# A change to a kernel

A Trainium2 kernel in raw Bass. Each change is traced through the code before it is run; then its result is given, and at the end why.

## The inputs

The reference program's inputs, by name, type and shape:

~~~text
x: float32 [8, 512, 288]
cond_1152: float32 [8, 288]
L0_cond_P: float32 [288, 64]
L0_cond_W: float32 [2016, 288]
L0_cond_b: float32 [2016]
L1_cond_w_adaln: float32 [288, 1728]
L1_cond_b_adaln: float32 [1728]
L1_cond_w_qkv: float32 [288, 864]
L1_cond_b_qkv: float32 [864]
L1_cond_w_proj: float32 [288, 288]
L1_cond_b_proj: float32 [288]
L1_cond_w_gate: float32 [288, 4]
L1_cond_w1: float32 [4, 288, 1152]
L1_cond_b1: float32 [4, 1152]
L1_cond_w2: float32 [4, 1152, 288]
L1_cond_b2: float32 [4, 288]
~~~

## The kernel

This version passes the check below. Parts that the changes do not touch are left out, as marked.

~~~python
from contextlib import ExitStack
import concourse.bass as bass
from concourse import mybir
F32 = mybir.dt.float32
F32R = mybir.dt.float32r
BF16 = mybir.dt.bfloat16
ALU = mybir.AluOpType
ACT = mybir.ActivationFunctionType
AX = mybir.AxisListType
NB, T, C = 8, 512, 288
NT = T // 128
D = 64
CH = 96
NCH = C // CH
NH = 16
HD = C // NH
# ... lines 17 to 23 left out
NE = 4
# ... lines 25 to 28 left out
VW = 20
# ... lines 30 to 38 left out
def build(nc, x, condT, P, WT, bU, w_adaln, b_adaln, w_qkv, b_qkv, w_proj, b_proj, w_gate, w1, b1T, w2, b2, out):
# ... lines 40 to 43 left out
    qk_d = nc.dram_tensor("qk_scratch", (2 * NH, NPART, HD, T), BF16).ap()
    xn_d = nc.dram_tensor("xn_scratch", (NB, 128, 5, T), F32).ap()
    with ExitStack() as ctx:
        def sb(name, shape, dt=F32, c=ctx):
            return c.enter_context(nc.sbuf_tensor(name, shape, dt))
        def sem(name):
            return ctx.enter_context(nc.semaphore(name))
        R = [ctx.enter_context(nc.psum_tensor(f"ringR{k}", [128, 512], F32)) for k in range(2)]
        ST = [ctx.enter_context(nc.psum_tensor(f"ringS{k}", [128, 2, 512], F32)) for k in range(2)]
        OB = [ctx.enter_context(nc.psum_tensor(f"bankO{k}", [128, 512], F32)) for k in range(2)]
        bank = [R[0][:], R[1][:], ST[0][:, 0], ST[0][:, 1], ST[1][:, 0], ST[1][:, 1], OB[0][:], OB[1][:]]
        ident = sb("ident", [128, 128])
# ... lines 56 to 60 left out
        ab = ctx.enter_context(ExitStack())
        wqh = sb("wqh", [128, 3, 3 * C], F32R, ab)
        wql = sb("wql", [128, 2, 3 * C], F32R, ab)
        wp = sb("wp", [CH, NCH, C], F32, ab)
        wgh = sb("wgh", [128, 3, NE], F32R, ab)
        wgl = sb("wgl", [128, 2, NE], F32R, ab)
        b2s = sb("b2s", [NE, C], F32, ab)
# ... lines 68 to 120 left out
        Qs = sb("Qs", [128, NH, T], BF16, ab)
        Ks = sb("Ks", [128, NH, T], BF16, ab)
        PT = sb("PT", [128, 2, NT, T], F32, ab)
        Va = sb("Va", [128, NT, NH, VW], F32, ab)
# ... lines 125 to 130 stand in the diff
        rstd = sb("rstd", [128, 2, NT], F32, ab)
        xh = sb("xh", [128, NT, XW], F32, ab)
        F = sb("F", [128, 3, T], F32, ab)
        Hh = sb("Hh", [128, 3, T], F32R, ab)
        Hl = sb("Hl", [128, 2, T], F32R, ab)
        Nh = sb("Nh", [128, 3, T], F32R, ab)
        Nl = sb("Nl", [128, 2, T], F32R, ab)
        QF = sb("QF", [128, 2, T], F32, ab)
        prt = sb("prt", [128, 2, NPART, T], BF16, ab)
        mx = sb("mx", [128, NT, NH // NT, NT], F32, ab)
# ... lines 141 to 149 stand in the diff
        modn = sb("modn", [128, 12], F32, ab)
        yt = sb("yt", [128, 2, C], F32, ab)
        lg = sb("lg", [128, NT, NE], F32, ab)
        k1 = sb("k1", [128, NT, NE], F32, ab)
        k2 = sb("k2", [128, NT, NE], F32, ab)
# ... lines 155 to 161 stand in the diff
        w1h = sb("w1h", [128, HT, 3, 128], F32R)
        w1l = sb("w1l", [128, HT, 2, 128], F32R)
        w2h = sb("w2h", [128, HT, C], F32R)
        w2l = sb("w2l", [128, HT, C], F32R)
        b1s = sb("b1s", [128, NE * HT])
        xn = sb("xn", [128, 2, 5, T], F32R)
        gc = sb("gc", [128, 2, C])
        GF = sb("GF", [128, 3, T])
        Gh = sb("Gh", [128, 3, T], F32R)
        Gl = sb("Gl", [128, 3, T], F32R)
# ... lines 172 to 174 left out
 lr_ready p_sq sq_ready rotm p_rot rot_ready rot_out
 qrE qrD sigma upd a0 V_ready XT_ready p_Y Y_ready p_X p_U U_ready
# ... lines 177 to 183 stand in the diff
        S = {n: sem(n) for n in names}
        qin = [sem(f"qk_in_quad{k}") for k in range(4)]
# ... lines 186 to 193 left out
        block = ctx.enter_context(nc.Block())
        def fixed(i, n):
# ... lines 196 to 201 stand in the diff
            return (R[0][:], R[1][:], OB[0][:], OB[1][:])[t]
        def wait_apart(engine, sem, value):
            engine.wait_ge(sem, value)
            engine.sem_inc(S["apart"], 1)
        def bc(ap, shape):
            return ap.to_broadcast(shape)
        @block.sync
        def _(sp):
# ... lines 210 to 230 left out
            sp.dma_start(wp[:], w_proj.rearrange("(t p) n -> p t n", p=CH)).then_inc(S["ld_misc"], 16)
            sp.dma_start(b2s[:], b2).then_inc(S["ld_misc"], 16)
            for m in range(MT):
                sp.dma_start(bqk[0:MROWS[m], m:m + 1],
                             b_qkv[m * HP * HD:m * HP * HD + MROWS[m]].rearrange("(p o) -> p o", o=1)).then_inc(S["ld_misc"], 16)
# ... lines 236 to 256 left out
            def load_front(i):
                if not (isinstance(i, int) and i == 0):
                    wait_apart(sp, S["xrot"], i * NT)
# ... lines 260 to 262 left out
                sp.dma_start(xin[:], x[i].rearrange("(t p) c -> p t c", p=128)).then_inc(S["ld_x"], 16)
                sp.dma_start(rot[:], rot_d[i]).then_inc(S["ld_rot"], 16)
# ... lines 265 to 271 stand in the diff
            def store_parts(i):
                for m in range(MT):
                    wait_apart(sp, S["qkl"], i * MT + m + 1)
                    n = MROWS[m] // HD
                    for p in range(NPART):
                        sp.dma_start(qk_d[m * HP:m * HP + n, p], prt[0:MROWS[m], m % 2, p, :]).then_inc(parts_out[m % 2], 16)
            def load_quad(i, q):
# ... lines 279 to 281 left out
                if not (isinstance(i, int) and i == 0):
                    wait_apart(sp, S["st_ps"], (i - 1) * 32 + 8 * q + 8)
                h = 4 * q
                for stack, base, groups in ((Ks, NH, ((0, 3, 0), (3, 2, 0), (5, 1, 0))), (Qs, 0, None)):
                    if groups:
                        for g, n, p in groups:
                            src = qk_d[base + h:base + h + 4, p:p + n].rearrange("h p d t -> (p d) h t")
                            sp.dma_start(stack[g * HD:(g + n) * HD, h:h + 4, :], src).then_inc(qin[q], 16)
                    else:
                        for g, p in enumerate((0, 0, 0, 1, 1, 2)):
                            src = qk_d[base + h:base + h + 4, p].rearrange("h d t -> d h t")
                            sp.dma_start(stack[g * HD:(g + 1) * HD, h:h + 4, :], src).then_inc(qin[q], 16)
            def load_max(i, q):
                wait_apart(sp, S["mT_sb"], i * 4 + q + 1)
                sp.dma_start(Qs[KROWS:KROWS + NPART, 4 * q:4 * q + 4, :], mTs[:, q % 2, :]).then_inc(m_in[q % 2], 16)
            def store_xn(i):
                sp.wait_ge(S["nHi"], i * 4 + 4)
                wait_apart(sp, S["nLo"], i * 2 + 2)
                sp.dma_start(xn_d[i, :, 0:2, :], Nh[:, 0:2, :].bitcast(F32)).then_inc(S["xn_out"], 16)
# ... lines 301 to 311 stand in the diff
                    load_quad(i, 2)
# ... lines 313 to 335 stand in the diff
            sp.dma_start(b1s[:], b1T).then_inc(S["ld_b1"], 16)
            def load_expert(e):
# ... lines 338 to 375 left out
        def _(pool):
# ... lines 377 to 417 left out
            pool.tensor_tensor(dg[:], bc(ident[0:NB, 0:NB].unsqueeze(2), [NB, NB, NSQ + 1]),
                               bc(fs[:].unsqueeze(1), [NB, NB, NSQ + 1]), ALU.mult).then_inc(S["expm_pool"], 1)
# ... lines 420 to 422 left out
            for t in range(NSQ):
# ... lines 424 to 432 left out
                pool.tensor_tensor(L[:], RR[:], bc(fsb[:, :, t:t + 1], [D, NB, D]), ALU.mult).then_inc(S["pch"], 1)
                pool.tensor_tensor(LT[:], RT[:], bc(fsb[:, :, t:t + 1], [D, NB, D]), ALU.mult).then_inc(S["pch"], 1)
# ... lines 435 to 440 left out
            pool.tensor_tensor(RT[:], RT[:], bc(ident[0:D, 0:D].unsqueeze(1), [D, NB, D]), ALU.subtract).then_inc(S["rotm"], 1)
# ... lines 442 to 444 left out
                pool.wait_ge(gate_out[k], 16 * NB // 2)
            pool.wait_ge(S["p_rot"], NB)
# ... lines 447 to 452 stand in the diff
                wait_apart(pool, chain_sem, i + 1)
                pool.tensor_tensor(rstd[:, k], ve[:, k], nhalf[:], ALU.pow).then_inc(out_sem, 1)
            def split_front(i):
                for c in range(3):
                    rows = 128 if c < 2 else STACK
                    wait_apart(pool, S["hF"], i * 3 + c + 1)
                    if c == 0 and not fixed(i, 0):
                        wait_apart(pool, S["v_ps"], i * NT)
# ... lines 461 to 464 left out
            def last_parts(i):
                for m in range(MT):
                    pool.wait_ge(S["qkm"], i * MT + m + 1)
                    pool.tensor_tensor(prt[0:MROWS[m], m % 2, 2, :], QF[0:MROWS[m], m % 2, :],
                                       prt[0:MROWS[m], m % 2, 1, :], ALU.subtract).then_inc(S["qkl"], 1)
            def split_tail(i):
                for c in range(3):
                    rows = 128 if c < 2 else STACK
                    wait_apart(pool, S["nF"], i * 3 + c + 1)
                    if c == 0 and not fixed(i, 0):
                        pool.wait_ge(S["xn_out"], i * 48)
                        wait_apart(pool, S["gl_ps"], i)
                    pool.tensor_copy(Nh[0:rows, c, :], F[0:rows, c, :]).then_inc(S["nHi"], 1)
# ... lines 478 to 498 stand in the diff
            eps_pow(NB - 1, 1, S["mvn"], S["rstd_n"], S["var_eps2"])
# ... lines 500 to 524 left out
        def _(act):
            act.wait_ge(S["ld_cond"], 16)
            act.activation(eT[:], cT[:], ACT.Exp, scale=-1.0).then_inc(S["e_silu"], 1)
            def side(k):
                if k == 2:
                    act.wait_ge(S["p_mods"], 1)
                    for s in range(4):
                        for c, rows in ((slice(0, 2), 128), (slice(2, 3), STACK)):
                            n = c.stop - c.start
                            src = bank[2][0:rows, s * 24 + c.start * 8:s * 24 + c.stop * 8].rearrange("p (c b) -> p c b", b=NB)
                            dst = modt[0:rows, :, 3 * s + c.start:3 * s + c.stop].rearrange("p b c -> p c b")
# ... lines 536 to 595 left out
            def z_out(i):
                act.wait_ge(S["z_ps"], i + 1)
                act.activation(zT[:], R[1][0:D, :], ACT.Copy).then_inc(S["z_sb"], 1)
            def hT_out(i, nosplit=False):
                act.wait_ge(S["ld_modf"], i * 16 + 16)
                for c in range(3):
                    rows = 128 if c < 2 else STACK
                    act.wait_ge(S["hT_ps"], i * 3 + c + 1)
                    if c == 0 and not fixed(i, 0):
                        act.wait_ge(S["hHi"], i * 4)
                        act.wait_ge(S["hLo"], i * 2)
                        if not fixed(i, 1):
                            act.wait_ge(S["nHi"], (i - 2) * 4)
                            act.wait_ge(S["nLo"], (i - 2) * 2)
                    act.activation(F[0:rows, c, :], R[c % 2][0:rows, :], ACT.Identity, scale=modf[0:rows, 3 + c:4 + c],
                                   bias=modf[0:rows, c:c + 1]).then_inc(S["hF"], 1)
            def qk_out(i):
                for m in range(MT):
                    rows = MROWS[m]
                    act.wait_ge(S["qk_ps"], i * MT + m + 1)
                    if m >= 2:
                        act.wait_ge(S["qkl"], i * MT + (m - 1))
                        act.wait_ge(parts_out[m % 2], parts_stored(i, m - 2))
                    elif not fixed(i, 0):
                        act.wait_ge(S["qkl"], i * MT)
                        act.wait_ge(parts_out[m % 2], parts_stored(i - 1, 4 - m % 2))
                    src = R[(m + 1) % 2][0:rows, :]
                    act.activation(QF[0:rows, m % 2, :], src, ACT.Identity, bias=bqk[0:rows, m:m + 1]).then_inc(S["qkF"], 1)
                    act.activation(prt[0:rows, m % 2, 0, :], src, ACT.Identity, bias=bqk[0:rows, m:m + 1])\
                        .then_inc(S["qkh"], 1)
            def mT_out(i, q):
                act.wait_ge(S["mT_ps"], i * 4 + q + 1)
                if q >= 2 or not fixed(i, 0):
                    act.wait_ge(m_in[q % 2], (i * 2 + q // 2) * 16)
                act.activation(mTs[:, q % 2, :], R[0][0:48, 0:64].bitcast(BF16), ACT.Copy).then_inc(S["mT_sb"], 1)
            def exps(i, h):
# ... lines 632 to 644 stand in the diff
                    rows = 128 if c < 2 else STACK
# ... lines 646 to 652 left out
                    act.activation(F[0:rows, c, :], R[c % 2][0:rows, :], ACT.Identity,
                                   scale=modn[0:rows, 9 + c:10 + c], bias=modn[0:rows, 6 + c:7 + c]).then_inc(S["nF"], 1)
            def gate_exp(i):
                act.wait_ge(S["top"], i + 1)
# ... lines 657 to 686 stand in the diff
            z_out(0)
# ... lines 688 to 699 stand in the diff
            cwT_out(NB - 1)
# ... lines 701 to 703 left out
            def gelus(e, g, later):
                for t in range(HT):
# ... lines 706 to 715 left out
                    act.activation(Gh[:, t % 3, :], GF[:, t % 3, :], ACT.Copy).then_inc(S["ghi"], 1)
# ... lines 717 to 723 left out
        def _(v):
# ... lines 725 to 810 left out
            link(v.reciprocal(dd[:, 1:2], dd[:, 0:1]))
            link(v.tensor_scalar(dd[:, 2:3], dd[:, 1:2], -2.0, None, ALU.mult))
            link(v.tensor_scalar(dd[:, 3:4], dd[:, 1:2], 2.0, None, ALU.mult))
            v.scalar_tensor_tensor(XX[:, 0, :], R[0][0:D, 0:D], dd[:, 2:3], striu[:], ALU.mult, ALU.mult)\
# ... lines 815 to 821 left out
            pu = bank[6][0:CH, 0:NCH * D].rearrange("p (t d) -> p t d", t=NCH)
            v.tensor_scalar(U[:, 1:NCH, :], pu[:, 1:NCH, :], -1.0, None, ALU.mult).then_inc(S["U_ready"], 1)
            v.scalar_tensor_tensor(U[:, 0, :], pu[:, 0, :], -1.0, ident[0:CH, 0:D], ALU.mult, ALU.add).then_inc(S["U_ready"], 1)
            v.tensor_scalar(UT[:, D:C], bank[7][0:D, D:C], -1.0, None, ALU.mult).then_inc(S["U_ready"], 1)
# ... lines 826 to 832 stand in the diff
                    v.wait_ge(S["delta_ps"], i * NT + t + 1)
                    v.tensor_tensor(X2[:, i, t, :], R[t % 2][:, 0:C], xin[:, t, :], ALU.add).then_inc(S["xrot"], 1)
                    wait_apart(v, S["xrot"], i * NT + t + 1)
                    v.bn_stats(st6[:, 0, t, :], X2[:, i, t, :]).then_inc(S["bst"], 1)
                for t in range(NT):
                    wait_apart(v, S["bst"], i * NT + t + 1)
                    v.bn_aggr(mv[:, 0, t, :], st6[:, 0, t, :]).then_inc(S["mvf"], 1)
            def normalise(i, k, ready, done):
                v.wait_ge(ready, i + 1)
                for t in range(NT):
# ... lines 843 to 845 left out
                    v.tensor_scalar(xh[:, t, 256:XW].rearrange("p (r n) -> p r n", r=3),
                                    bc(last.unsqueeze(1), [128, 3, 32]), mv[:, k, t, 0:1], rstd[:, k, t:t + 1],
                                    ALU.subtract, ALU.mult).then_inc(done, 1)
            def norm_front(i):
                if not fixed(i, 0):
                    v.wait_ge(S["hT_ps"], i * 3)
                    if not fixed(i, 1):
                        v.wait_ge(S["nT_ps"], (i - 2) * 3)
                normalise(i, 0, S["rstd_f"], S["xh_f1"])
            def h_lo(i):
                if not (isinstance(i, int) and i == 0):
                    v.wait_ge(S["v_ps"], i * NT)
# ... lines 858 to 860 left out
            def qk_parts(i):
                for m in range(MT):
                    rows, s = MROWS[m], m % 2
                    v.wait_ge(S["qkF"], i * MT + m + 1)
                    v.wait_ge(S["qkh"], i * MT + m + 1)
                    v.tensor_tensor(QF[0:rows, s, :], QF[0:rows, s, :], prt[0:rows, s, 0, :], ALU.subtract)\
                        .then_inc(S["qkr"], 1)
# ... lines 868 to 874 stand in the diff
                                    bv[:].rearrange("p (h d) -> p h d", h=NH), ALU.add).then_inc(S["v_sb"], 1)
            def maxima(i, h):
                q, s = h // 4, h % 4
                for t in range(NT):
                    v.wait_ge(S["s_ps"], i * 64 + (4 * h + t + 1))
                    v.tensor_reduce(mx[:, q, s, t:t + 1], R[t % 2][:], AX.X, ALU.max, negate=True).then_inc(S["smax"], 1)
            def max_parts(i, q):
                v.wait_ge(S["smax"], i * 64 + 16 * (q + 1))
                if q:
                    v.wait_ge(S["mT_ps"], i * 4 + q)
                else:
                    v.wait_ge(S["mT_ps"], i * 4)
                m = mx[:, q].rearrange("p h t -> p (h t)")
                first = i * 16 + 4 * q
                v.tensor_copy(mp[:, 0, :], m).then_inc(S["mparts"], 1)
                v.wait_ge(S["mparts"], first + 1)
                v.tensor_tensor(mr[:], m, mp[:, 0, :], ALU.subtract).then_inc(S["mparts"], 1)
                v.wait_ge(S["mparts"], first + 2)
# ... lines 893 to 908 stand in the diff
                    v.wait_ge(S["proj_ps"], i * NT + t + 1)
                    v.tensor_tensor(yt[:, t % 2, :], R[t % 2][:, 0:C], bp[:], ALU.add).then_inc(S["yg"], 1)
                    v.wait_ge(S["yg"], i * 8 + 2 * t + 1)
                    v.tensor_tensor(yt[:, t % 2, :], yt[:, t % 2, :], gat[:, 0, :], ALU.mult).then_inc(S["yg"], 1)
                    v.wait_ge(S["yg"], i * 8 + 2 * t + 2)
                    v.tensor_tensor(X2[:, i, t, :], X2[:, i, t, :], yt[:, t % 2, :], ALU.add).then_inc(S["x2_1"], 1)
                    wait_apart(v, S["x2_1"], i * NT + t + 1)
                    v.bn_stats(st6[:, 1, t, :], X2[:, i, t, :]).then_inc(S["bst2"], 1)
                for t in range(NT):
                    wait_apart(v, S["bst2"], i * NT + t + 1)
                    v.bn_aggr(mv[:, 1, t, :], st6[:, 1, t, :]).then_inc(S["mvn"], 1)
            def norm_tail(i):
                v.wait_ge(S["nT_ps"], i * 3)
                fronts = i + 3 if not isinstance(i, int) else min(i + 3, NB)
                v.wait_ge(S["hT_ps"], fronts * 3)
                normalise(i, 1, S["rstd_n"], S["xh_n"])
# ... lines 925 to 943 left out
            def top2(i):
                step, n = seq(i, NLG)
                v.wait_ge(S["gl_ps"], i + 1)
                step(v.tensor_copy(lg[:], R[0][:, 0:NT * NE].rearrange("p (t e) -> p t e", t=NT)))
                step(v.tensor_reduce(m12[:, 0, :], lg[:], AX.X, ALU.max))
                step(v.tensor_tensor(l2[:], lg[:], bc(m12[:, 0, :].unsqueeze(2), [128, NT, NE]), ALU.is_equal))
                first_of(step, k1, l2)
                step(v.scalar_tensor_tensor(l2[:], k1[:], -3.0e38, lg[:], ALU.mult, ALU.add))
                step(v.tensor_reduce(m12[:, 1, :], l2[:], AX.X, ALU.max))
                step(v.tensor_tensor(l2[:], l2[:], bc(m12[:, 1, :].unsqueeze(2), [128, NT, NE]), ALU.is_equal))
                first_of(step, k2, l2)
                v.tensor_tensor(m12[:, 2, :], m12[:, 1, :], m12[:, 0, :], ALU.subtract).then_inc(S["top"], 1)
                assert n[0] == NLG
            def weights(i):
                v.wait_ge(S["g_exp"], i + 1)
                w = S["cw_ready"]
                v.tensor_scalar(m12[:, 0, :], m12[:, 3, :], 1.0, None, ALU.add).then_inc(w, 1)
                v.wait_ge(w, i * 6 + 1)
                v.reciprocal(m12[:, 1, :], m12[:, 0, :]).then_inc(w, 1)
                v.wait_ge(w, i * 6 + 2)
                v.tensor_tensor(k2[:], k2[:], bc(m12[:, 3, :].unsqueeze(2), [128, NT, NE]), ALU.mult).then_inc(w, 1)
                v.wait_ge(w, i * 6 + 3)
                v.tensor_tensor(k1[:], k1[:], k2[:], ALU.add).then_inc(w, 1)
                v.wait_ge(w, i * 6 + 4)
                v.tensor_tensor(cw[:, i], k1[:], bc(m12[:, 1, :].unsqueeze(2), [128, NT, NE]), ALU.mult).then_inc(w, 1)
                v.tensor_tensor(lg[:], k1[:], bc(m12[:, 1, :].unsqueeze(2), [128, NT, NE]), ALU.mult).then_inc(w, 1)
            def b2_add(i):
                for t in range(NT):
                    v.wait_ge(S["b2_ps"], i * NT + t + 1)
# ... lines 973 to 1021 stand in the diff
            top2(NB - 1)
            weights(NB - 1)
            b2_add(NB - 1)
# ... lines 1025 to 1054 left out
        def _(pe):
            mm = pe.matmul
            def side(k):
                if k == 2:
                    pe.wait_ge(S["ld_wad"], 16 * 26)
                    pe.wait_ge(S["s_silu"], 3)
                    for s, sec in enumerate((0, 1, 3, 4)):
                        for c in range(3):
                            rows = 128 if c < 2 else STACK
                            dst = bank[2][0:rows, s * 24 + c * 8:s * 24 + c * 8 + 8]
# ... lines 1065 to 1198 left out
            def f_xT(i):
                pe.wait_ge(S["ld_x"], i * 16 + 16)
                transposed(i, xin, CH, S["xT_ps"], S["xT_sb"])
            def f_z(i):
                pe.wait_ge(S["xT_sb"], i * 3 + 3)
                r = ring(1, S["z_sb"], i + 1)
                for c in range(NCH):
                    last = mm(r[0:D, :], U[:, c, :], xT[:, c, :], start=(c == 0), stop=(c == NCH - 1))
                last.then_inc(S["z_ps"], 1)
            def f_delta(i):
                pe.wait_ge(S["z_sb"], i + 1)
                pe.wait_ge(S["ld_rot"], i * 16 + 16)
                for t in range(NT):
                    r = ring(t, S["xrot"], i * NT + t + 1)
                    mm(r[:, 0:C], zT[:, t * 128:(t + 1) * 128], rot[:], start=True, stop=True).then_inc(S["delta_ps"], 1)
            def f_hT(i):
                pe.wait_ge(S["xh_f1"], i * 8 + 8)
                transposed(i, xh, 128, S["hT_ps"], S["hF"])
            def f_qk(i):
                pe.wait_ge(S["hHi"], i * 4 + 4)
                pe.wait_ge(S["hLo"], i * 2 + 2)
                for m in range(MT):
# ... lines 1221 to 1223 left out
                    split_mm(r[0:rows, :],
                             (lambda c: wqh[0:128 if c < 2 else STACK, c, cols], lambda c: wql[:, c, cols]),
                             (lambda c: Hh[0:128 if c < 2 else STACK, c, :], lambda c: Hl[:, c, :]), 512)\
                        .then_inc(S["qk_ps"], 1)
            def m_v(i):
                for t in range(NT):
                    tok = slice(t * 128, (t + 1) * 128)
                    r = ring(t, S["v_sb"], i * NT + t + 1)
                    split_mm(r[:, 0:C],
                             (lambda c: Hh[0:128 if c < 2 else STACK, c, tok], lambda c: Hl[:, c, tok]),
                             (lambda c: wqh[0:128 if c < 2 else STACK, c, 2 * C:3 * C], lambda c: wql[:, c, 2 * C:3 * C]), C)\
                        .then_inc(S["v_ps"], 1)
            def m_scores(i, h, t):
                r = ring(t, S["smax"], i * 64 + (4 * h + t + 1))
                mm(r[:], Qs[0:KROWS, h, t * 128:(t + 1) * 128], Ks[0:KROWS, h, :], start=True, stop=True)\
                    .then_inc(S["s_ps"], 1)
            def m_shifted(i, h, k):
                if h % 4 == 0 and k == 0:
                    pe.wait_ge(m_in[h // 4 % 2], (i * 2 + (h // 8 + 1)) * 16)
                if h or not fixed(i, 0):
                    pe.wait_ge(S["expd"], i * 32 + (2 * h - 1 + k))
                for n in range(2):
                    kt = 2 * k + n
# ... lines 1247 to 1266 stand in the diff
                pe.sem_inc(S["apart"], 1)
# ... lines 1268 to 1281 stand in the diff
                transposed(i, xh, 128, S["nT_ps"], S["nF"])
            def t_gate(i):
                pe.wait_ge(S["nHi"], i * 4 + 4)
                pe.wait_ge(S["nLo"], i * 2 + 2)
                r = ring(0, S["lgc"], i * 20 + 1)
                for t in range(NT):
                    tok = slice(t * 128, (t + 1) * 128)
                    last = split_mm(r[:, t * NE:(t + 1) * NE],
                                    (lambda c: Nh[0:128 if c < 2 else STACK, c, tok], lambda c: Nl[:, c, tok]),
                                    (lambda c: wgh[0:128 if c < 2 else STACK, c, :], lambda c: wgl[:, c, :]), NE)
                last.then_inc(S["gl_ps"], 1)
            def t_cwT(i):
                pe.wait_ge(S["cw_ready"], i * 6 + 6)
                r = ring(0, S["cwT_sb"], i + 1)
                for t in range(NT):
                    last = pe.transpose(r[0:NE, t * 128:(t + 1) * 128], lg[:, t, :], ident[:])
                last.then_inc(S["cwT_ps"], 1)
            def t_b2(i):
# ... lines 1300 to 1351 stand in the diff
            f_z(0)
            f_delta(0)
            f_hT(0)
# ... lines 1355 to 1371 stand in the diff
            t_gate(NB - 1)
            t_cwT(NB - 1)
            t_b2(NB - 1)
            pe.wait_ge(S["x2_2"], NB * NT)
            def group(e, pair, u, later):
# ... lines 1377 to 1386 left out
                def combine(t):
# ... lines 1388 to 1390 left out
                    for m in range(NT):
                        tok = slice(m * 128, (m + 1) * 128)
                        dst = m2_bank(m)[:, 0:C]
# ... lines 1394 to 1435 left out
~~~

## The check

Each version is built for the chip and then run in the instruction-level simulator with its race detector on. The run must end, and the outputs must be finite and agree with the reference within bounds. A version can fail by a data race, a semaphore race, a deadlock, NaN or inf, wrong values, a read of memory that it has not written, or a refusal by the build. The simulator fills memory that was never written with NaN and refuses most reads of bytes that still belong to an earlier tile.

## Change 1, to the kernel above

~~~diff
--- before.py
+++ after.py
@@ -125,6 +125,7 @@
         xin = sb("xin", [128, NT, C], F32, ab)
         xT = sb("xT", [CH, NCH, T], F32, ab)
         zT = sb("zT", [D, T], F32, ab)
+        oTh = sb("oTh", [VW, T], F32, ab)
         st6 = sb("st6", [128, 2, NT, 6], F32, ab)
         mv = sb("mv", [128, 2, NT, 2], F32, ab)
         ve = sb("ve", [128, 2, NT], F32, ab)
@@ -141,9 +142,8 @@
         mr = sb("mr", [128, 16], F32, ab)
         mp = sb("mp", [128, NPART, 16], BF16, ab)
         mTs = sb("mTs", [48, 2, 128], BF16, ab)
-        rec = sb("rec", [128, 2, NT, NT], F32, ab)
+        rec = sb("rec", [128, 2, NT, 2], F32, ab)
         o = sb("o", [128, NT, C], F32, ab)
-        oT = sb("oT", [CH, NCH, T], F32, ab)
         gat = sb("gat", [128, 2, C], F32, ab)
         rot = sb("rot", [D, C], F32, ab)
         modf = sb("modf", [128, 12], F32, ab)
@@ -155,7 +155,6 @@
         us = sb("us", [128, NT, NE], F32, ab)
         l2 = sb("l2", [128, NT, NE], F32, ab)
         m12 = sb("m12", [128, 4, NT], F32, ab)
-        cwT = sb("cwT", [NE, T], F32, ab)
         ab.close()
         wr = sb("wr", [128, HT, 3, 128], F32)
         vr = sb("vr", [128, HT, C], F32)
@@ -177,7 +176,7 @@
  wq_split dch pch
  kones vones ld_x ld_rot ld_modf ld_modn ld_gat
  xT_ps xT_sb z_ps z_sb delta_ps xrot bst mvf var_eps rstd_f xh_f1 hT_ps hF hHi hLo
- qk_ps qkF qkh qkr qkm qkl v_ps v_sb s_ps smax mparts mT_ps mT_sb st_ps expd av_ps orec o_sb oT_ps oT_sb proj_ps yg x2_1
+ qk_ps qkF qkh qkr qkm qkl v_ps v_sb s_ps smax mparts mT_ps mT_sb st_ps expd av_ps avT tok_ps orec o_sb oT_ps oT_sb proj_ps yg x2_1
  bst2 mvn var_eps2 rstd_n xh_n nT_ps nF nHi nLo xn_out
  gl_ps lgc top g_exp cw_ready cwT_ps cwT_sb b2_ps b2g x2_2
  ld_b1 w_free w_hi w_lo m1_ps gelu ghi glo m2_ps eg acc apart""".split()
@@ -196,6 +195,7 @@
             return isinstance(i, int) and i == n
         def parts_stored(i, m):
             return (i * (3 - m % 2) + (m // 2 + 1)) * NPART * 16
+        tok = [OB[1][:, 256 * k:256 * k + NT * 2 * VW].rearrange("p (t s d) -> p t s d", t=NT, s=2) for k in range(2)]
         def m1_bank(t):
             return (ST[0][:, 0, :], ST[0][:, 1, :], ST[1][:, 0, :])[t % 3]
         def m2_bank(t):
@@ -265,7 +265,7 @@
                 sp.dma_start(modf[:], mod_d[i]).then_inc(S["ld_modf"], 16)
             def load_tail(i):
                 if not (isinstance(i, int) and i == 0):
-                    sp.wait_ge(S["nF"], i * 3)
+                    wait_apart(sp, S["nF"], i * 3)
                     wait_apart(sp, S["b2g"], i * NT)
                 sp.dma_start(modn[:], mod_d[i]).then_inc(S["ld_modn"], 16)
                 sp.dma_start(gat[:], gate_d[i].partition_broadcast(128)).then_inc(S["ld_gat"], 16)
@@ -301,11 +301,10 @@
                 sp.dma_start(xn_d[i, :, 2:4, :], Nl[:].bitcast(F32)).then_inc(S["xn_out"], 16)
                 sp.dma_start(xn_d[i, 0:STACK, 4, :], Nh[0:STACK, 2, :].bitcast(F32)).then_inc(S["xn_out"], 16)
             load_front(0)
-            load_tail(0)
             store_parts(0)
             for q in range(4):
                 load_quad(0, q)
-            def sequence(i, first=False, last=False):
+            def sequence(i, first=False, second=False, last=False):
                 if not last:
                     load_front(i + 1)
                 if not first:
@@ -313,23 +312,23 @@
                 load_max(i, 0)
                 if not first:
                     load_quad(i, 3)
+                    load_tail(i - 1)
                 load_max(i, 1)
                 load_max(i, 2)
                 if not last:
                     store_parts(i + 1)
                     load_quad(i + 1, 0)
-                if not first:
-                    store_xn(i - 1)
                 load_max(i, 3)
                 if not last:
                     load_quad(i + 1, 1)
                 if not first:
-                    load_tail(i)
+                    store_xn(i - 1)
             sequence(0, first=True)
-            sequence(1)
+            sequence(1, second=True)
             with sp.Fori(2, NB - 1) as i:
                 sequence(i)
             sequence(NB - 1, last=True)
+            load_tail(NB - 1)
             store_xn(NB - 1)
             sp.wait_ge(S["xn_out"], NB * 48)
             sp.wait_ge(S["x2_2"], NB * NT)
@@ -447,6 +446,8 @@
             pool.memset(Ks[96:128], 1.0).then_inc(S["kones"], 1)
             pool.wait_ge(S["kones"], 1)
             pool.memset(Va[:, :, :, HD:HD + 1], 1.0).then_inc(S["vones"], 1)
+            pool.wait_ge(S["vones"], 1)
+            pool.memset(Va[:, :, :, HD + 1:VW], 0.0).then_inc(S["vones"], 1)
             def eps_pow(i, k, mean_sem, out_sem, chain_sem):
                 wait_apart(pool, mean_sem, i * NT + NT)
                 pool.tensor_scalar(ve[:, k], mv[:, k, :, 1], 1.0, 1e-6, ALU.mult, ALU.add).then_inc(chain_sem, 1)
@@ -478,21 +479,19 @@
                 pool.wait_ge(S["nHi"], i * 4 + 3)
                 pool.tensor_tensor(Nh[32:64, 2, :], F[32:64, 2, :], Nh[32:64, 2, :].bitcast(F32), ALU.subtract)\
                     .then_inc(S["nHi"], 1)
-            def sequence(i, first=False, last=False):
+            def sequence(i, first=False, second=False, last=False):
                 if not last:
                     eps_pow(i + 1, 0, S["mvf"], S["rstd_f"], S["var_eps"])
-                if not first:
-                    eps_pow(i - 1, 1, S["mvn"], S["rstd_n"], S["var_eps2"])
-                if not last:
                     split_front(i + 1)
                     last_parts(i + 1)
                 if not first:
+                    eps_pow(i - 1, 1, S["mvn"], S["rstd_n"], S["var_eps2"])
                     split_tail(i - 1)
             eps_pow(0, 0, S["mvf"], S["rstd_f"], S["var_eps"])
             split_front(0)
             last_parts(0)
             sequence(0, first=True)
-            sequence(1)
+            sequence(1, second=True)
             with pool.Fori(2, NB - 1) as i:
                 sequence(i)
             sequence(NB - 1, last=True)
@@ -632,13 +631,18 @@
                 for k in range(2):
                     act.wait_ge(S["st_ps"], i * 32 + (2 * h + k + 1))
                     if h >= 2 or not fixed(i, 0):
-                        act.wait_ge(S["av_ps"], i * NH + (h - 1))
+                        act.wait_ge(S["av_ps"], i * 32 + (2 * (h - 2) + k + 1))
                     act.activation(PT[:, h % 2, 2 * k:2 * k + 2, :], ST[k][:], ACT.Exp, scale=SCALE)\
                         .then_inc(S["expd"], 1)
+            def av_out(i, h):
+                act.wait_ge(S["av_ps"], i * 32 + (2 * h + 2))
+                if h or not fixed(i, 0):
+                    act.wait_ge(S["tok_ps"], i * NH + h)
+                act.activation(oTh[:], OB[0][0:VW, :], ACT.Copy).then_inc(S["avT"], 1)
             def oT_out(i):
                 for c in range(NCH):
                     act.wait_ge(S["oT_ps"], i * 3 + c + 1)
-                    act.activation(oT[:, c, :], R[c % 2][0:CH, :], ACT.Copy).then_inc(S["oT_sb"], 1)
+                    act.activation(xT[:, c, :], R[c % 2][0:CH, :], ACT.Copy).then_inc(S["oT_sb"], 1)
             def nT_out(i):
                 act.wait_ge(S["ld_modn"], i * 16 + 16)
                 for c in range(3):
@@ -657,30 +661,34 @@
                 act.activation(m12[:, 3, :], m12[:, 2, :], ACT.Exp).then_inc(S["g_exp"], 1)
             def cwT_out(i):
                 act.wait_ge(S["cwT_ps"], i + 1)
-                act.activation(cwT[:], R[0][0:NE, :], ACT.Copy).then_inc(S["cwT_sb"], 1)
-            def sequence(i, first=False, last=False):
+                act.activation(zT[0:NE, :], R[0][0:NE, :], ACT.Copy).then_inc(S["cwT_sb"], 1)
+            def sequence(i, first=False, second=False, last=False):
                 for h in range(NH):
-                    if h == 15 and not first:
-                        cwT_out(i - 1)
+                    if h == 4 and not (first or second):
+                        cwT_out(i - 2)
                     if h < 8 and not first:
                         exps(i - 1, h + 8)
                     if h >= 8:
                         exps(i, h - 8)
+                    if h >= 10:
+                        av_out(i, h - 10)
+                    elif not first:
+                        av_out(i - 1, h + 6)
+                    if h == 2 and not (first or second):
+                        gate_exp(i - 2)
                     if h == 8 and not last:
                         xT_out(i + 1)
-                    if h == 9:
+                    if h == 9 and not last:
+                        z_out(i + 1)
+                    if h == 11:
+                        if not last:
+                            hT_out(i + 1)
                         if not first:
                             oT_out(i - 1)
-                        if not last:
-                            z_out(i + 1)
-                    if h == 11 and not last:
-                        hT_out(i + 1)
                     if h == 12 and not last:
                         qk_out(i + 1)
-                    if h == 13 and not first:
+                    if h == 15 and not first:
                         nT_out(i - 1)
-                    if h == 14 and not first:
-                        gate_exp(i - 1)
                     if h % 4 == 3:
                         mT_out(i, h // 4)
             xT_out(0)
@@ -688,12 +696,18 @@
             hT_out(0)
             qk_out(0)
             sequence(0, first=True)
-            sequence(1)
+            sequence(1, second=True)
             with act.Fori(2, NB - 1) as i:
                 sequence(i)
             sequence(NB - 1, last=True)
-            for h in range(8, NH):
-                exps(NB - 1, h)
+            for h in range(8, NH + 2):
+                if h == 12:
+                    cwT_out(NB - 2)
+                if h < NH:
+                    exps(NB - 1, h)
+                av_out(NB - 1, h - 2)
+                if h == 10:
+                    gate_exp(NB - 2)
             oT_out(NB - 1)
             nT_out(NB - 1)
             gate_exp(NB - 1)
@@ -826,7 +840,7 @@
             v.scalar_tensor_tensor(UT[:, 0:D], bank[7][0:D, 0:D], -1.0, ident[0:D, 0:D], ALU.mult, ALU.add)\
                 .then_inc(S["U_ready"], 1)
             v.wait_ge(S["rot_out"], 16)
-            v.wait_ge(S["vones"], 1)
+            v.wait_ge(S["vones"], 2)
             def xrot(i):
                 v.wait_ge(S["ld_x"], i * 16 + 16)
                 for t in range(NT):
@@ -868,7 +882,7 @@
                     v.wait_ge(S["qkr"], i * MT + m + 1)
                     v.tensor_copy(prt[0:rows, s, 1, :], QF[0:rows, s, :]).then_inc(S["qkm"], 1)
             def v_out(i):
-                v.wait_ge(S["av_ps"], i * NH)
+                v.wait_ge(S["av_ps"], i * 32)
                 for t in range(NT):
                     v.wait_ge(S["v_ps"], i * NT + t + 1)
                     v.tensor_tensor(Va[:, t, :, 0:HD], R[t % 2][:, 0:C].rearrange("p (h d) -> p h d", h=NH),
@@ -893,16 +907,16 @@
                 v.tensor_copy(mp[:, 1, :], mr[:]).then_inc(S["mparts"], 1)
                 v.wait_ge(S["mparts"], first + 3)
                 v.tensor_tensor(mp[:, 2, :], mr[:], mp[:, 1, :], ALU.subtract).then_inc(S["mparts"], 1)
-            def o_out(i, q):
-                v.wait_ge(S["av_ps"], i * NH + 4 * q + 4)
-                src = OB[q % 2][:, 0:4 * NT * VW].rearrange("p (h t d) -> p h t d", h=4, t=NT)
-                v.reciprocal(rec[:, q % 2], src[:, :, :, HD]).then_inc(S["orec"], 1)
-                v.wait_ge(S["orec"], i * 4 + q + 1)
-                if q == 0:
+            def o_out(i, p):
+                v.wait_ge(S["tok_ps"], i * NH + 2 * p + 2)
+                src = tok[p % 2]
+                v.reciprocal(rec[:, p % 2], src[:, :, :, HD]).then_inc(S["orec"], 1)
+                v.wait_ge(S["orec"], i * 8 + p + 1)
+                if p == 0:
                     v.wait_ge(S["oT_ps"], i * 3)
-                for s in range(4):
-                    v.tensor_tensor(o[:, :, (4 * q + s) * HD:(4 * q + s + 1) * HD], src[:, s, :, 0:HD],
-                                    bc(rec[:, q % 2, s, :].unsqueeze(2), [128, NT, HD]), ALU.mult).then_inc(S["o_sb"], 1)
+                v.tensor_tensor(o[:, :, 2 * p * HD:2 * (p + 1) * HD].rearrange("p t (s d) -> p t s d", s=2),
+                                src[:, :, :, 0:HD], bc(rec[:, p % 2].unsqueeze(3), [128, NT, 2, HD]), ALU.mult)\
+                    .then_inc(S["o_sb"], 1)
             def x2_attn(i):
                 v.wait_ge(S["ld_gat"], i * 16 + 16)
                 for t in range(NT):
@@ -973,49 +987,50 @@
                     v.tensor_tensor(yt[:, t % 2, :], R[(t + 1) % 2][:, 0:C], gat[:, 1, :], ALU.mult).then_inc(S["b2g"], 1)
                     v.wait_ge(S["b2g"], i * NT + t + 1)
                     v.tensor_tensor(X2[:, i, t, :], X2[:, i, t, :], yt[:, t % 2, :], ALU.add).then_inc(S["x2_2"], 1)
-            def sequence(i, first=False, last=False):
+            def sequence(i, first=False, second=False, last=False):
                 for h in range(NH):
-                    if h == 15 and not first:
-                        b2_add(i - 1)
+                    if h == 4 and not (first or second):
+                        b2_add(i - 2)
                     maxima(i, h)
                     if h % 4 == 3:
                         max_parts(i, h // 4)
-                    if h == 12:
-                        o_out(i, 0)
-                    if h in (0, 4, 8) and not first:
-                        o_out(i - 1, h // 4 + 1)
+                    if h in (12, 14):
+                        o_out(i, (h - 12) // 2)
+                    if h % 2 == 0 and h <= 10 and not first:
+                        o_out(i - 1, h // 2 + 2)
+                    if h == 2 and not (first or second):
+                        top2(i - 2)
+                        weights(i - 2)
                     if h == 8:
                         v_out(i)
-                    if h == 10:
-                        if not last:
-                            xrot(i + 1)
-                        if not first:
-                            x2_attn(i - 1)
-                        if not last:
-                            norm_front(i + 1)
+                    if h == 10 and not last:
+                        xrot(i + 1)
+                        norm_front(i + 1)
                     if h == 11 and not last:
                         h_lo(i + 1)
-                    if h == 12:
-                        if not last:
-                            qk_parts(i + 1)
-                        if not first:
-                            norm_tail(i - 1)
+                    if h == 12 and not last:
+                        qk_parts(i + 1)
                     if h == 13 and not first:
+                        x2_attn(i - 1)
+                    if h == 14 and not first:
+                        norm_tail(i - 1)
+                    if h == 15 and not first:
                         n_lo(i - 1)
-                    if h == 14 and not first:
-                        top2(i - 1)
-                        weights(i - 1)
             xrot(0)
             norm_front(0)
             h_lo(0)
             qk_parts(0)
             sequence(0, first=True)
-            sequence(1)
+            sequence(1, second=True)
             with v.Fori(2, NB - 1) as i:
                 sequence(i)
             sequence(NB - 1, last=True)
-            for q in range(1, 4):
-                o_out(NB - 1, q)
+            for p in range(2, 8):
+                o_out(NB - 1, p)
+                if p == 3:
+                    top2(NB - 2)
+                    weights(NB - 2)
+                    b2_add(NB - 2)
             x2_attn(NB - 1)
             norm_tail(NB - 1)
             n_lo(NB - 1)
@@ -1247,20 +1262,23 @@
                     last = mm(ST[k][:, n, :], Ks[0:KROWS + NPART, h, kt * 128:(kt + 1) * 128], Qs[0:KROWS + NPART, h, :],
                               start=True, stop=True)
                 last.then_inc(S["st_ps"], 1)
-            def m_av(i, h):
-                q, s = h // 4, h % 4
-                if h == 0:
+            def m_av(i, h, k):
+                if h == 0 and k == 0:
                     pe.wait_ge(S["v_sb"], i * NT + NT)
-                if s == 0:
-                    if q >= 2 or not fixed(i, 0):
-                        pe.wait_ge(S["o_sb"], i * 16 + (q - 1) * 4)
-                pe.wait_ge(S["expd"], i * 32 + (2 * h + 2))
-                for t in range(NT):
-                    dst = OB[q % 2][:, (s * NT + t) * VW:(s * NT + t) * VW + HD + 1]
-                    for kt in range(NT):
-                        last = mm(dst, PT[:, h % 2, kt, t * 128:(t + 1) * 128], Va[:, kt, h, 0:HD + 1],
-                                  start=(kt == 0), stop=(kt == NT - 1))
+                if k == 0 and (h or not fixed(i, 0)):
+                    pe.wait_ge(S["avT"], i * NH + h)
+                pe.wait_ge(S["expd"], i * 32 + (2 * h + k + 1))
+                for kt in (2 * k, 2 * k + 1):
+                    last = mm(OB[0][0:VW, :], Va[:, kt, h, :], PT[:, h % 2, kt, :], start=(kt == 0), stop=(kt == NT - 1))
                 last.then_inc(S["av_ps"], 1)
+            def m_tok(i, h):
+                p = h // 2
+                if h % 2 == 0 and (p >= 2 or not fixed(i, 0)):
+                    pe.wait_ge(S["o_sb"], i * 8 + (p - 1))
+                wait_apart(pe, S["avT"], i * NH + (h + 1))
+                for t in range(NT):
+                    last = pe.transpose(tok[p % 2][:, t, h % 2, :], oTh[:, t * 128:(t + 1) * 128], ident[0:VW, 0:VW])
+                last.then_inc(S["tok_ps"], 1)
             def m_mT(i, q):
                 pe.wait_ge(S["mparts"], i * 16 + 4 * q + 4)
                 r = ring(0, S["mT_sb"], i * 4 + q + 1)
@@ -1268,14 +1286,14 @@
                 pe.transpose(r[0:48, 0:64].bitcast(BF16), mp[:].rearrange("p k n -> p (k n)"), identb[:])\
                     .then_inc(S["mT_ps"], 1)
             def t_oT(i):
-                pe.wait_ge(S["o_sb"], i * 16 + 16)
+                pe.wait_ge(S["o_sb"], i * 8 + 8)
                 transposed(i, o, CH, S["oT_ps"], S["oT_sb"])
             def t_proj(i):
                 pe.wait_ge(S["oT_sb"], i * 3 + 3)
                 for t in range(NT):
                     r = ring(t, S["yg"], i * 8 + 2 * t + 1)
                     for c in range(NCH):
-                        last = mm(r[:, 0:C], oT[:, c, t * 128:(t + 1) * 128], wp[:, c, :], start=(c == 0), stop=(c == NCH - 1))
+                        last = mm(r[:, 0:C], xT[:, c, t * 128:(t + 1) * 128], wp[:, c, :], start=(c == 0), stop=(c == NCH - 1))
                     last.then_inc(S["proj_ps"], 1)
             def t_nT(i):
                 pe.wait_ge(S["xh_n"], i * 8 + 8)
@@ -1300,52 +1318,52 @@
                 pe.wait_ge(S["cwT_sb"], i + 1)
                 for t in range(NT):
                     r = ring(t + 1, S["b2g"], i * NT + t + 1)
-                    mm(r[:, 0:C], cwT[:, t * 128:(t + 1) * 128], b2s[:], start=True, stop=True).then_inc(S["b2_ps"], 1)
-            def sequence(i, first=False, last=False):
+                    mm(r[:, 0:C], zT[0:NE, t * 128:(t + 1) * 128], b2s[:], start=True, stop=True).then_inc(S["b2_ps"], 1)
+            def sequence(i, first=False, second=False, last=False):
                 for h in range(NH):
-                    if h < 8:
-                        st = None if first else (i - 1, h + 8)
-                        av = None if first else (i - 1, h + 7)
-                    else:
-                        st = (i, h - 8)
-                        av = (i, h - 9) if h > 8 else (None if first else (i - 1, NH - 1))
+                    def behind(n):
+                        return (i, h - n) if h >= n else None if first else (i - 1, h - n + NH)
+                    st, av, tk = behind(8), behind(10), behind(11)
                     if h % 4 == 0:
                         pe.wait_ge(qin[h // 4], (i + 1) * 144)
-                    if h == 15 and not first:
-                        t_cwT(i - 1)
-                        t_b2(i - 1)
+                    if h == 4 and not (first or second):
+                        t_cwT(i - 2)
+                        t_b2(i - 2)
                     m_scores(i, h, 0)
                     m_scores(i, h, 1)
+                    if tk:
+                        m_tok(*tk)
+                    if av:
+                        m_av(*av, 0)
                     if st:
                         m_shifted(*st, 0)
                     m_scores(i, h, 2)
+                    if av:
+                        m_av(*av, 1)
+                    m_scores(i, h, 3)
                     if st:
                         m_shifted(*st, 1)
-                    m_scores(i, h, 3)
-                    if av:
-                        m_av(*av)
+                    if h == 2 and not (first or second):
+                        t_gate(i - 2)
                     if h == 8:
                         m_v(i)
                         if not last:
                             f_xT(i + 1)
-                    if h == 9:
+                    if h == 9 and not last:
+                        f_z(i + 1)
+                    if h == 10 and not last:
+                        f_delta(i + 1)
+                    if h == 11:
+                        if not last:
+                            f_hT(i + 1)
                         if not first:
                             t_oT(i - 1)
-                        if not last:
-                            f_z(i + 1)
-                    if h == 10:
-                        if not last:
-                            f_delta(i + 1)
-                        if not first:
-                            t_proj(i - 1)
-                    if h == 11 and not last:
-                        f_hT(i + 1)
                     if h == 12 and not last:
                         f_qk(i + 1)
                     if h == 13 and not first:
+                        t_proj(i - 1)
+                    if h == 15 and not first:
                         t_nT(i - 1)
-                    if h == 14 and not first:
-                        t_gate(i - 1)
                     if h % 4 == 3:
                         m_mT(i, h // 4)
             f_xT(0)
@@ -1355,17 +1373,28 @@
             f_qk(0)
             pe.wait_ge(S["kones"], 1)
             sequence(0, first=True)
-            sequence(1)
+            sequence(1, second=True)
             with pe.Fori(2, NB - 1) as i:
                 read[:] = [(S["mT_sb"], i * 4), (S["smax"], i * 64)]
                 sequence(i)
             read[:] = [(S["mT_sb"], (NB - 1) * 4), (S["smax"], (NB - 1) * 64)]
             sequence(NB - 1, last=True)
-            for h in range(8, NH):
-                m_shifted(NB - 1, h, 0)
-                m_shifted(NB - 1, h, 1)
-                m_av(NB - 1, h - 1)
-            m_av(NB - 1, NH - 1)
+            for h in range(8, NH + 3):
+                if h == 12:
+                    t_cwT(NB - 2)
+                    t_b2(NB - 2)
+                if h - 3 < NH:
+                    m_tok(NB - 1, h - 3)
+                if h - 2 < NH:
+                    m_av(NB - 1, h - 2, 0)
+                if h < NH:
+                    m_shifted(NB - 1, h, 0)
+                if h - 2 < NH:
+                    m_av(NB - 1, h - 2, 1)
+                if h < NH:
+                    m_shifted(NB - 1, h, 1)
+                if h == 10:
+                    t_gate(NB - 2)
             t_oT(NB - 1)
             t_proj(NB - 1)
             t_nT(NB - 1)
~~~

### Trace

**1. Hunks in order.**
- Buffers: `oTh` [20,512] F32 is added, `rec` becomes [128,2,4,2], and `oT` and `cwT` are removed.
- Names: semaphores `avT`, `tok_ps`. `tok[0]` and `tok[1]` are columns 0..159 and 256..415 of `OB[1]`.
- sync: `load_tail` runs later as `load_tail(i - 1)`, and `store_xn` moves to the sequence end.
- Pool: zeros go into `Va[..., 19:20]` and `vones` reaches 2. The tail `eps_pow` moves after the front work.
- ACT: the `exps` wait is recounted, `av_out` is new, `oT_out` writes `xT`, `cwT_out` writes `zT[0:NE]`, and gate and cwT work lags two images.
- DVE: `v_out` waits `av_ps` at `i * 32`. `o_out` works per pair of heads.
- PE: `m_av(i, h, k)` makes a transposed product in `OB[0]`. `m_tok` transposes back, and slots are set by `behind(8)`, `behind(10)`, `behind(11)`.

**2. New operands.** HD = 288/16 = 18, VW = 20. `mm(OB[0][0:VW, :], Va[:, kt, h, :], PT[...])` has K = 128, M = 20, N = 512, which fills one bank exactly. Column 18 of `Va` is the ones and column 19 the new zeros. DVE waits `vones` 2 before any `v_out`, and `m_av` waits `v_sb`, so every stationary byte is written. `m_tok` takes [20,128] to [128,20] with a 20 by 20 identity, all F32. The shapes are legal.

**3. Does the `PT` recount hold?** `exps(i, h)` waits `av_ps` at `i * 32 + (2 * (h - 2) + k + 1)`, and `m_av` increments once per half. For i=1, h=0, k=0 the value is 29, which is head 14, half 0 of image 0: the last reader of that `PT` half. The recount is exact.

**4. Reused `xT` and `zT`.** `oT_out(i-1)` writes `xT` after `oT_ps`, which PE raises at slot 11, after `f_z(i+1)` at slot 9. MATMULs complete in program order, as the Trainium skill states for TensorE, so the old reads are done. `cwT_out(i-2)` writes `zT` after `cwT_ps` at slot 4, behind the previous `f_delta`. The next `z_out` waits `z_ps`, raised after `t_b2`. Both reuses close on PE order.

**5. The ring state at the loop head.** `read[:] = [(S["mT_sb"], i * 4), (S["smax"], i * 64)]` names scores as the last user of `R[1]`, yet slot 15 now ends with `t_nT`, whose chunk 1 uses `R[1]`. `m_mT` follows on `R[0]`, whose previous user is chunk 2. Its release is `nF` at the third count, and ACT raises chunk 1's count before that. The body of `ring` is left out. With its evident meaning, `m_mT` already covers the skipped wait.

**6. Can PE and DVE meet in `OB[1]`?** `m_tok` for pair p waits only `o_sb` at `i * 8 + (p - 1)`, so pair p-1 may still be under `o_out` while PE writes the other half of the same bank. The Trainium skill says a PE write and a VectorE read in one bank and quadrant collide even at disjoint columns. For image 0:
- Pair 0 is read by `o_out(0, 0)` at DVE slot 12. Pair 1 starts at PE slot 13, after `f_qk(1)`. The ring waits of `f_qk` run through `qk_out`, whose `qkl` waits depend on `qk_parts(1)`, issued after `o_out(0, 0)`. This one is held back.
- Pair 1 is read at DVE slot 14. Head 4 is transposed at PE slot 15, after `smax` of slot 14 and `avT` 5. Neither follows `o_out(0, 1)`.

A bank conflict is possible there. ACT must first do a 1024-column `exps` and then `av_out(0, 4)`, which makes the transpose late, so the overlap in time is not certain.

**7. `v_out` against the new lag of `m_av`.** The wait is `v.wait_ge(S["av_ps"], i * 32)`: all 16 heads of image i-1, both halves. At h = 8, `behind(10)` gives `h - n + NH` = 8 - 10 + 16 = 14. So PE slot 8 issues `m_av(i - 1, 14, 0)` and `m_av(i - 1, 14, 1)`. Head 15 is issued at slot 9. In the old code `av` at h = 8 was `(i - 1, NH - 1)`, issued before `m_v(i)`.

**8. Run by hand.** For i = 0, `av_ps` must be at least 0, which passes. For i = 1:
- PE reaches the end of slot 8 with `av_ps` at 2·15 = 30.
- PE then enters `m_v(1)`. `ring(t, S["v_sb"], i * NT + t + 1)` alternates two banks. t = 0 and t = 1 follow the score evacuations and raise `v_ps` to 5 and 6. t = 2 needs `R[0]` again, so it waits `v_sb` = 5.
- DVE finishes `maxima(1, 8)` and `o_out(0, 6)` (tok heads 12 and 13 are issued at PE slots 7 and 8). It enters `v_out(1)` and waits `av_ps` at 32.
- `v_sb` = 5 comes only from `v_out(1)`. `av_ps` = 31 and 32 come only from `m_av(0, 15, ...)` at PE slot 9, behind the blocked `m_v(1)`.

**9. Is there a way out?** The only printed increment of `av_ps` is in `m_av`, and PE issues in order. Even if `ring` did not block in `m_v`, `R[0]` would be overwritten unread, which the two-entry `read` list exists to prevent. `f_xT(2)`, which follows in the same slot, also rings on these banks. The cycle is PE `m_v(1)` → DVE `v_out(1)` → PE slot 9.

**10. Remaining places.** `load_tail(i - 1)` waits `b2g` of image i-2, raised at slot 4, and its data is needed at slots 13 and 15. `t_oT(i-1)` at slot 11 needs eight `o_sb` counts, the last from DVE slot 10. Neither adds a cycle.

**11. Weighing.** The cycle of steps 7 and 8 arises on every schedule in the second image. The shared `OB[1]` bank could be reported earlier, in image 0, but rests on timing or on how strictly bank sharing is judged. The forecast is that the run stops with PE and DVE waiting on each other, `av_ps` at 30 against 32.

Verdict before the run: it deadlocks (chance of passing: 3 in 100).

### Result

The version failed with a data race.

~~~text
PsumBankConflict: PSUM bank conflict (core 0): PE WRITE(bankO1) and the earlier DVE READ(bankO1) both use PSUM bank 7, partitions 0-31, and nothing orders them: the earlier instruction is DVE instruction #1013 and engine PE is only synchronized with DVE instructions through #1011.
Prior Instruction I-5592 : DVE TensorTensor wait:S[orec]>=2 out=[dt.float32@o_set+36:[[1152, 128], [288, 4], [1, 36]]] in=[dt.float32@bankO1_set+256:[[512, 128], [20, 8], [1, 18]], dt.float32@rec_set+8:[[16, 128], [1, 8], [0, 18]]] op=AluOpType.mult  update:S[o_sb]++1
Current Instruction I-10059 :  PE Matmult out=[dt.float32@bankO1_set:[[512, 128], [1, 20]]] in=[dt.float32@ident_set:[[128, 20], [1, 20]], dt.float32@oTh_set:[[512, 20], [1, 128]]] start_tensor_calc=True stop_tensor_calc=True is_transpose=True tile_size=(32, 128) tile_position=(0, 0) 
~~~

## Trying a fix

Step 6 found it: `o_set+36` and `bankO1_set+256` are pair 1 of image 0; the `Matmult` starts head 4. `m_tok` needs `o_sb` at `i * 8 + p`. Steps 7 to 9 give the hidden deadlock: `m_v` and `v_out` belong in slot 9, behind head 15's `m_av`.

~~~diff
--- before.py
+++ after.py
@@ -1002,5 +1002,5 @@
                         top2(i - 2)
                         weights(i - 2)
-                    if h == 8:
+                    if h == 9:
                         v_out(i)
                     if h == 10 and not last:
@@ -1274,6 +1274,6 @@
             def m_tok(i, h):
                 p = h // 2
-                if h % 2 == 0 and (p >= 2 or not fixed(i, 0)):
-                    pe.wait_ge(S["o_sb"], i * 8 + (p - 1))
+                if h % 2 == 0 and (p >= 1 or not fixed(i, 0)):
+                    pe.wait_ge(S["o_sb"], i * 8 + p)
                 wait_apart(pe, S["avT"], i * NH + (h + 1))
                 for t in range(NT):
@@ -1346,10 +1346,10 @@
                     if h == 2 and not (first or second):
                         t_gate(i - 2)
-                    if h == 8:
+                    if h == 8 and not last:
+                        f_xT(i + 1)
+                    if h == 9:
                         m_v(i)
                         if not last:
-                            f_xT(i + 1)
-                    if h == 9 and not last:
-                        f_z(i + 1)
+                            f_z(i + 1)
                     if h == 10 and not last:
                         f_delta(i + 1)
~~~

Every pair's first transpose now follows the last read of the pair before, which DVE issues one slot earlier, so the wait closes no cycle, in the tail either. In slot 9 `av_ps` reaches `i * 32` before `m_v(i)`, and `m_av(i, 0, 0)` in slot 10 still finds `v_sb` raised. The remaining risk is the body of `ring` and other left-out waits in the lagged tail work, which no run has reached yet. Chance of passing: 77 in 100.

The patched version passed the check.

The run confirms that the patch cures the race: the conflict is gone and nothing else showed, though the patched version was not run on a chip. It gives up PE filling one half of `OB[1]` while `o_out` reads the other; the two halves of `tok` now buy no such overlap. The move of `m_v` and `v_out` was not tested alone, so the hidden deadlock, which rests on the left-out body of `ring`, is not shown.

## Why change 1 failed

The rule is in the message and on the Trainium skill's PSUM page: guard by bank and quadrant, not by address. Before the change the same lag, `(q - 1) * 4`, was safe because `OB[q % 2]` put neighbouring groups in different banks. A chip is exposed too: that page measured a TensorE write against a VectorE read at disjoint columns raising `PSUM_COLLISION`. Whether these two overlap in time was not run.

The trace in hindsight. Step 6 found the exact pair and was right that no wait orders them. It then wrote "the overlap in time is not certain", and step 11 ranked the conflict second, leaving open "how strictly bank sharing is judged". The message says "nothing orders them": the missing edge is enough, whatever the timing. The check's race detector and the wait `(p - 1)`, read together, would have shown it. Image 0 comes before image 1, so it is met first.

The cycle of steps 7 to 9 recounts correctly: 30 of 32 `av_ps` when PE enters `m_v(1)`. It was never run, and the body of `ring` is left out, so the deadlock is likely rather than shown.

To carry over. When double buffers move from two PSUM banks into two halves of one bank, recount every wait that lags by one buffer: in each 32-partition quadrant, an access by one engine to either half must be ordered, before or after, with every access by another engine to either half. Treat a missing order as a certain failure of the race detector, whatever the timing.
